# A change to a kernel

A Trainium2 kernel in raw Bass. Each change is traced through the code before it is run; then its result is given, and at the end why.

## The inputs

From the reference program:

~~~python
kernel_name = 'mk_decoder_preln_d1_seqx_r8_33bf95'
~~~

The reference program's inputs, by name, type and shape:

~~~text
x: float32 [16, 56, 256]
ctx_2048: float32 [16, 1500, 256]
L0_attn_W_Q: float32 [16, 256, 128]
L0_attn_W_K: float32 [16, 256, 128]
L0_attn_W_V: float32 [16, 256, 128]
L0_attn_W_O: float32 [16, 128, 256]
L0_attn_b_Q: float32 [16, 128]
L0_attn_b_K: float32 [16, 128]
L0_attn_b_V: float32 [16, 128]
L0_attn_b_O: float32 [256]
L0_xattn_ln_w: float32 [256]
L0_xattn_ln_b: float32 [256]
L0_xattn_wq: float32 [2048, 256]
L0_xattn_wq_scale: float32 []
L0_xattn_q_in_scale: float32 [256]
L0_xattn_wqx: float32 [2048, 256]
L0_xattn_wqx_scale: float32 []
L0_xattn_qx_in_scale: float32 [256]
L0_xattn_wk: float32 [1024, 256]
L0_xattn_wk_scale: float32 []
L0_xattn_k_in_scale: float32 [256]
L0_xattn_wv: float32 [1024, 256]
L0_xattn_wv_scale: float32 []
L0_xattn_v_in_scale: float32 [256]
L0_xattn_w_kv_x: float32 [2048, 256]
L0_xattn_qln_w: float32 [128]
L0_xattn_qln_b: float32 [128]
L0_xattn_kln_w: float32 [128]
L0_xattn_kln_b: float32 [128]
L0_xattn_qxln_w: float32 [128]
L0_xattn_qxln_b: float32 [128]
L0_xattn_kxln_w: float32 [128]
L0_xattn_kxln_b: float32 [128]
L0_xattn_wproj: float32 [256, 4096]
L0_xattn_proj_w_scale: float32 []
L0_xattn_proj_in_scale: float32 []
L0_xattn_proj_smooth: float32 [4096]
L0_ffn_norm_w: float32 [256]
L0_ffn_gate_w: float32 [16, 256]
L0_ffn_gate_b: float32 [16]
L0_ffn_w1: float32 [16, 512, 256]
L0_ffn_b1: float32 [16, 512]
L0_ffn_w2: float32 [16, 256, 256]
L0_ffn_b2: float32 [16, 256]
~~~

## The kernel

This version passes the check below. Parts that the changes do not touch are left out, as marked.

~~~python
from contextlib import ExitStack
import numpy as np
import concourse.bass as bass
from concourse import mybir
F32 = mybir.dt.float32
F32R = mybir.dt.float32r
BF16 = mybir.dt.bfloat16
U16 = mybir.dt.uint16
ALU = mybir.AluOpType
ACT = mybir.ActivationFunctionType
AX_X = mybir.AxisListType.X
B, S, C = 16, 56, 256
SC = 1500
NH, G, D = 16, 8, 128
HPG = NH // G
KC = C // 128
# ... lines 17 to 20 left out
CH = 512
TT_C, NT_C = 125, 12
E, I, TOPK = 16, 256, 4
# ... lines 24 to 28 left out
V_LNW, V_LNB, V_QS, V_KS, V_QXS, V_VS, V_NW = 0, 2, 4, 6, 8, 10, 12
V_QLW, V_QLB, V_KLW, V_KLB, V_QXLW, V_QXLB, V_KXLW, V_KXLB = 14, 15, 16, 17, 18, 19, 20, 21
V_SQ, V_SK, V_SQX, V_SV, V_SPW, V_SPI = 22, 23, 24, 25, 26, 27
# ... lines 32 to 44 left out
        self.sem = nc.alloc_semaphore(name)
# ... lines 46 to 66 left out
def normalise_phase(nc, k, mode):
    with Phase(nc) as ctx:
        ctx.callback(ctx.clear)
        def sb(name, shape, dt=F32):
            return ctx.enter_context(nc.sbuf_tensor(f"{mode}_{name}", shape, dt))
# ... lines 72 to 93 left out
        with nc.Block() as block:
# ... lines 95 to 102 left out
            def _(dve):
                link = Chain(dve, dve_step)
                def norm(r, dst, src, scale_only=False):
# ... lines 106 to 117 left out
                    dve.sem_inc(pow_in.sem, 1)
# ... lines 119 to 128 left out
                if mode == "attn":
                    norm(0, xn, k.x)
                    dve.sem_inc(normed.sem, 1)
# ... lines 132 to 134 left out
                elif mode == "xattn":
                    norm(0, xn, k.x)
                    norm(1, xn, xn)
                    dve.sem_inc(normed.sem, 1)
# ... lines 139 to 148 left out
                else:
                    norm(0, k.xh, k.x)
                    norm(1, xn, k.xh, scale_only=True)
                    dve.sem_inc(normed.sem, 1)
# ... lines 153 to 162 left out
            def _(act):
                for j in range(4):
# ... lines 165 to 170 left out
                    elif mode == "xattn":
                        ins = act.activation(dst, src, ACT.Identity, scale=k.vec[:, V_LNW + c:V_LNW + c + 1],
                                             bias=k.vec[:, V_LNB + c:V_LNB + c + 1])
                    else:
                        ins = act.mul(dst, src, k.vec[:, V_NW + c:V_NW + c + 1])
# ... lines 176 to 189 left out
def attention_phase(nc, k):
    NTC = 4
    NCH = 6
    NST = 2
    with Phase(nc) as ctx:
        ctx.callback(ctx.clear)
        def sb(name, shape, dt=F32):
            return ctx.enter_context(nc.sbuf_tensor(f"a_{name}", shape, dt))
        def bank(name, shape):
            return ctx.enter_context(nc.psum_tensor(f"a_{name}", shape, F32))
        def sig(name, per_unit=1):
            return Signal(nc, ctx, f"a_{name}", 2 * per_unit)
        w_raw = [sb(f"w_raw{j}", [128, KC, CH]) for j in range(NST)]
# ... lines 203 to 211 left out
        v = sb("v", [T2, HH, D])
# ... lines 213 to 224 left out
        w_loaded = [sig(f"w_loaded{j}") for j in range(NST)]
# ... lines 226 to 229 left out
        cosined, cross_done, tok_done = sig("cosined", NTC), sig("cross_done", NTC), sig("tok_done", NTC)
        turned, turned_read = sig("turned", NTC), sig("turned_read", NTC)
# ... lines 232 to 238 left out
        wait, there = pipe.wait, pipe.there
        def first(i, m):
            return isinstance(i, int) and i == 0 and m == 0
        with nc.Block() as block:
            @block.sync
            def _(sp):
                for c in range(2 * NCH):
                    if c >= NST:
                        old = c - NST
                        sp.wait_ge(w_lo_done[old // NCH].sem, old % NCH + 1)
                    sp.dma_start(w_raw[c % NST][:], k.d_attn_w[c // NCH, c % NCH]).then_inc(w_loaded[c % NST].sem, 16)
# ... lines 250 to 252 left out
            def weight_hi(act, c):
                act.wait_ge(w_loaded[c % NST].sem, 16 * (c // NST + 1))
                act.activation(w_hi[:, c], w_raw[c % NST][:], ACT.Copy).then_inc(w_hi_done.sem, 1)
            def weight_lo(eng, c):
                eng.wait_ge(w_hi_done.sem, c + 1)
                eng.tensor_tensor(w_lo[:, c], w_raw[c % NST][:], w_hi[:, c].bitcast(F32),
                                  ALU.subtract).then_inc(w_lo_done[c // NCH].sem, 1)
            @block.scalar
            def _(act):
                for c in range(NCH):
                    weight_hi(act, c)
                def body(i):
# ... lines 265 to 275 left out
                    def unturn(m, c):
# ... lines 277 to 280 left out
                        wait(act, turned, i, NTC * m + c + 1)
# ... lines 282 to 296 left out
                    for m in range(2):
# ... lines 298 to 312 left out
                        if first(i, m):
                            for c in range(NTC, NCH):
# ... lines 315 to 317 left out
            def _(pool):
                def body(i):
                    def cross(m, c):
# ... lines 321 to 323 left out
                        wait(pool, tok_done, i, NTC * m + c - 1)
                        src = biased[c % 2][:].rearrange("p (h e two) -> p h e two", h=4, two=2)
                        dst = crossed[c % 2][:].rearrange("p (h e two) -> p h e two", h=4, two=2)
                        sin = k.sin[:, 0:D // 2].unsqueeze(1).to_broadcast([T2, 4, D // 2])
                        nsin = k.sin[:, D // 2:D].unsqueeze(1).to_broadcast([T2, 4, D // 2])
                        pool.tensor_tensor(dst[:, :, :, 0], src[:, :, :, 1], nsin, ALU.mult)
                        pool.tensor_tensor(dst[:, :, :, 1], src[:, :, :, 0], sin, ALU.mult).then_inc(cross_done.sem, 1)
                        if first(i, m):
                            weight_lo(pool, NCH + c)
                    def weigh(m, s):
# ... lines 334 to 336 left out
                        pool.tensor_tensor(sc[s][:], sc[s][:], sm[:, s, :].unsqueeze(2).to_broadcast([T2, 4, T2]),
                                           ALU.mult).then_inc(weighed.sem, 1)
                    for m in range(2):
                        if m == 0 and there(i, 0):
                            wait(pool, xhi_done, i, 1)
                            pool.tensor_tensor(x_lo[:], k.xT[:, :, bass.ds(i * T2, T2)], x_hi[:].bitcast(F32),
                                               ALU.subtract).then_inc(xlo_done.sem, 1)
# ... lines 344 to 349 left out
                        if first(i, m):
                            for c in range(NTC, NCH):
# ... lines 352 to 354 left out
            def _(dve):
                dve.sem_inc(summed_read.sem, 1)
                for c in range(NCH):
                    weight_lo(dve, c)
                def body(i):
                    def add_bias(m, c, out):
                        wait(dve, projected, i, NCH * m + c + 1)
                        at = R_BQKV + (m * NCH + c) * CH
                        dve.tensor_tensor(out, pj[c % 2][:], k.rows[0:T2, at:at + CH], ALU.add).then_inc(bias_done.sem, 1)
                    def rotate(m, c):
# ... lines 365 to 368 left out
                        wait(dve, turned, i, NTC * m + c - 1)
                        cos = k.cos[:, :].unsqueeze(1).to_broadcast([T2, 4, D])
                        dve.tensor_tensor(tok[c % 2][:].rearrange("p (h e) -> p h e", h=4),
                                          biased[c % 2][:].rearrange("p (h e) -> p h e", h=4), cos,
                                          ALU.mult).then_inc(cosined.sem, 1)
                    def rotated(m, c):
                        if not there(i, m):
                            return
                        wait(dve, cosined, i, NTC * m + c + 1)
                        wait(dve, cross_done, i, NTC * m + c + 1)
                        dve.tensor_tensor(tok[c % 2][:], tok[c % 2][:], crossed[c % 2][:], ALU.add).then_inc(tok_done.sem, 1)
                    def values(m, s):
# ... lines 381 to 383 left out
                        add_bias(m, NTC + s, v[:, 4 * s:4 * s + 4, :].rearrange("p h e -> p (h e)"))
                    def mask(m, s):
# ... lines 386 to 389 left out
                        dve.tensor_tensor(sc[s][:], ps[s][:], k.cmask[:, :].unsqueeze(1).to_broadcast([T2, 4, T2]),
                                          ALU.mult).then_inc(masked.sem, 1)
                        wait(dve, masked, i, 2 * m + s + 1)
                        dve.tensor_reduce(mx[:, s, :], sc[s][:], AX_X, ALU.max,
                                          apply_absolute_value=True).then_inc(maxed.sem, 1)
                    def shift(m, s):
# ... lines 396 to 399 left out
                        dve.tensor_tensor(ab[s][:], ab[s][:], mx[:, s, :].unsqueeze(2).to_broadcast([T2, 4, T2]),
                                          ALU.subtract).then_inc(shifted.sem, 1)
                    def row_sums(m, s):
# ... lines 403 to 406 left out
                        dve.tensor_tensor(sc[s][:], ab[s][:], sg[s][:], ALU.mult).then_inc(sum_step.sem, 1)
                        wait(dve, sum_step, i, n + 1)
                        dve.tensor_reduce(sm[:, s, :], sc[s][:], AX_X, ALU.add,
                                          apply_absolute_value=True).then_inc(sum_step.sem, 1)
                        wait(dve, sum_step, i, n + 2)
                        dve.tensor_scalar(sm[:, s, :], sm[:, s, :], 1e-6, None, ALU.add).then_inc(sum_step.sem, 1)
                        wait(dve, sum_step, i, n + 3)
                        dve.reciprocal(sm[:, s, :], sm[:, s, :]).then_inc(inverted.sem, 1)
                    def add_up(m):
# ... lines 416 to 421 left out
                        dve.tensor_tensor(xp, po[:], xp, ALU.add).then_inc(summed_read.sem, 1)
# ... lines 423 to 442 left out
            def _(pe):
                def body(i):
                    def project(m, c):
                        if not there(i, m):
                            return
                        if isinstance(i, int) and i == 0:
                            pe.wait_ge(w_lo_done[m].sem, c + 1)
                        if m == 0 and c == 0:
                            wait(pe, xlo_done, i, 1)
                        wait(pe, bias_done, i, NCH * m + c - 1)
                        terms = [(x, w, kc) for kc in range(KC) for x, w in ((x_hi, w_hi), (x_hi, w_lo), (x_lo, w_hi))]
                        for n, (x, w, kc) in enumerate(terms):
                            ins = pe.matmul(pj[c % 2][:], x[:, kc, :], w[:, NCH * m + c, kc, :], start=n == 0,
                                            stop=n == len(terms) - 1)
                        ins.then_inc(projected.sem, 1)
                    def turn(m, c):
                        if not there(i, m):
                            return
                        wait(pe, tok_done, i, NTC * m + c + 1)
                        if c < 3:
                            wait(pe, turned_read, i, NTC * m + (c if c else -1))
                        else:
                            wait(pe, turned_read, i, NTC * m)
                            wait(pe, w_turned_read, i, 2 * m)
                        for h in range(4):
                            ins = pe.transpose(tp[c // 3][:, h, :], tok[c % 2][:, h * D:(h + 1) * D], k.ident[0:T2, 0:T2])
                        ins.then_inc(turned.sem, 1)
                    def turn_weights(m, s):
# ... lines 471 to 473 left out
                        if s == 0:
                            wait(pe, turned_read, i, NTC * (m + 1))
# ... lines 476 to 479 left out
                    def mix(m, s):
                        if not there(i, m):
                            return
                        wait(pe, w_turned_read, i, 2 * m + s + 1)
                        wait(pe, bias_done, i, NCH * (m + 1) if s else NCH * m + NTC + 1)
                        wait(pe, mixed_read, i, 2 * m + s)
                        for h in range(4):
                            ins = pe.matmul(pz[:, h, :], v[:, 4 * s + h, :], aT[s][:, h, :], start=True, stop=True)
                        ins.then_inc(mixed.sem, 1)
# ... lines 489 to 498 left out
                    def score(m):
                        if not there(i, m):
                            return
                        wait(pe, turned_read, i, NTC * (m + 1))
# ... lines 503 to 508 left out
                    for m in range(2):
                        if m == 0:
                            score(m - 1)
                        project(m, 0)
                        if m == 1:
                            score(m - 1)
                        project(m, 1)
                        sum_heads(m - 2, 0)
                        turn(m, 0)
                        project(m, 2)
                        project(m, 3)
# ... lines 520 to 522 left out
                        project(m, 4)
                        mix(m - 1, 0)
                        turn_weights(m - 1, 1)
                        turn(m, 2)
                        project(m, 5)
                        turn(m, 3)
                        mix(m - 1, 1)
# ... lines 530 to 532 left out
def xattn_phase(nc, k):
    NTC = 5
    NCH = 6
    NST = 3
    SRC = (0, 0, 1, 2, 2, 3)
    INS = (V_QS, V_QS, V_KS, V_QXS, V_QXS, V_VS)
    OUTS = (V_SQ, V_SQ, V_SK, V_SQX, V_SQX, V_SV)
    LNW = (V_QLW, V_QLW, V_KLW, V_QXLW, V_QXLW)
    with Phase(nc) as ctx:
        ctx.callback(ctx.clear)
        def sb(name, shape, dt=F32):
            return ctx.enter_context(nc.sbuf_tensor(f"b_{name}", shape, dt))
        def bank(name, shape):
            return ctx.enter_context(nc.psum_tensor(f"b_{name}", shape, F32))
        def sig(name, per_unit=1):
# ... lines 548 to 553 stand in the diff
        sq = [sb(f"sq{j}", [T2, CH]) for j in range(2)]
        ss = sb("ss", [T2, 4, 4])
        rs = sb("rs", [T2, 4, 4])
        mhalf = sb("mhalf", [T2, 4])
        tok = [sb(f"tok{j}", [T2, CH]) for j in range(2)]
        qkT = sb("qkT", [128, HH + 4, T2])
# ... lines 560 to 564 left out
        v = sb("v", [T2, 4, D])
# ... lines 566 to 573 left out
        pj = [bank(f"pj{j}", [T2, CH]) for j in range(3)]
        tp = [bank(f"tp{j}", [128, 4, T2]) for j in range(2)]
        ps = [bank(f"ps{j}", [T2, 4, T2]) for j in range(2)]
        pzb = bank("pz", [128, 512])
        pz = pzb[:, 0:4 * T2].rearrange("p (h t) -> p h t", h=4)
        pqb = pzb[0:T2, 4 * T2:4 * T2 + HH].rearrange("p (a g) -> p a g", a=HPG)
# ... lines 580 to 585 stand in the diff
        squared, sq_summed, vared, powed = sig("squared", NTC), sig("sq_summed", NTC), sig("vared", NTC), sig("powed", NTC)
        tok_done, turned, turned_read = sig("tok_done", NTC), sig("turned", NTC), sig("turned_read", NTC)
        qb_made, qb_done, qxs_done = sig("qb_made"), sig("qb_done"), sig("qxs_done")
        qx_hi_done, qx_lo_done, qx_stored = sig("qx_hi_done"), sig("qx_lo_done"), sig("qx_stored", 128)
        scored, masked, maxed, shifted = sig("scored", 2), sig("masked", 2), sig("maxed", 2), sig("shifted", 2)
        exped, row_summed, inverted, weighed = sig("exped", 2), sig("row_summed", 2), sig("inverted", 2), sig("weighed", 2)
# ... lines 592 to 596 left out
        wait, there = pipe.wait, pipe.there
        def first(i, m):
            return isinstance(i, int) and i == 0 and m == 0
        with nc.Block() as block:
            @block.sync
            def _(sp):
                for c in range(2 * NCH):
                    if c >= NST:
                        sp.wait_ge(w_lo_done.sem, c - NST + 1)
                    sp.dma_start(w_raw[c % NST][:], k.d_xattn_w[c // NCH, c % NCH]).then_inc(w_loaded[c % NST].sem, 16)
                def body(i):
                    def store_core(m):
# ... lines 609 to 612 left out
                        sp.sem_inc(dma_begun.sem, 1)
                        sp.dma_start(k.d_core[bass.ds(pair, 1), :, hh * HH:(hh + 1) * HH, :]
                                     .rearrange("a p h s -> p (a h) s"), cq[:]).then_inc(cq_stored.sem, 16)
                    def store_queries(m):
# ... lines 617 to 620 left out
                        sp.sem_inc(dma_begun.sem, 1)
                        wait(sp, qb_done, i, m + 1)
                        sp.sem_inc(dma_begun.sem, 1)
# ... lines 624 to 630 left out
                                             .rearrange("a s g -> (a s) g"),
                                             qb[b2 * S:(b2 + 1) * S, a, :]).then_inc(qx_stored.sem, 16)
                    for m in range(2):
                        store_queries(m - 1)
                        store_core(m - 1)
                pipe.run(sp, body)
# ... lines 637 to 646 stand in the diff
                    def square(m, c):
                        if not there(i, m):
                            return
                        wait(act, projected, i, NCH * m + c + 1)
                        wait(act, sq_summed, i, NTC * m + max(c - 1, 0))
                        act.activation(sq[c % 2][:], pj[c % 3][:], ACT.Square).then_inc(squared.sem, 1)
# ... lines 653 to 657 left out
                    def unturn(m, c):
                        if not there(i, m):
                            return
                        wait(act, turned, i, NTC * m + c + 1)
# ... lines 662 to 666 left out
                        act.activation(dst, tp[TP_OF[c]][:], ACT.Identity, scale=k.vec[:, LNW[c]:LNW[c] + 1],
                                       bias=k.vec[:, LNW[c] + 1:LNW[c] + 2]).then_inc(turned_read.sem, 1)
# ... lines 669 to 681 left out
                    def context_queries(m):
                        if not there(i, m):
                            return
                        wait(act, turned_read, i, NTC * (m + 1))
                        wait(act, qx_lo_done, i, m)
                        act.mul(qxs[:], qxT[:], k.vec[:, V_KXLW:V_KXLW + 1]).then_inc(qxs_done.sem, 1)
# ... lines 688 to 716 left out
            def weight_lo(pool, c):
                pool.wait_ge(w_hi_done.sem, c + 1)
                pool.tensor_tensor(w_lo[:, c], w_raw[c % NST][:], w_hi[:, c].bitcast(F32),
                                   ALU.subtract).then_inc(w_lo_done.sem, 1)
            @block.gpsimd
            def _(pool):
# ... lines 723 to 726 left out
                def body(i):
                    def power(m, c):
                        if not there(i, m):
                            return
                        wait(pool, vared, i, NTC * m + c + 1)
                        pool.tensor_tensor(rs[:, c % 4, :], ss[:, c % 4, :], mhalf[:], ALU.pow).then_inc(powed.sem, 1)
                    def weigh(m, s):
# ... lines 734 to 736 left out
                        pool.tensor_tensor(sc[s][:], sc[s][:], sm[:, s, :].unsqueeze(2).to_broadcast([T2, 4, T2]),
                                           ALU.mult).then_inc(weighed.sem, 1)
                    def queries_lo(m):
# ... lines 740 to 742 left out
                        pool.tensor_tensor(qx_lo[:], qxs[:], qx_hi[:].bitcast(F32), ALU.subtract).then_inc(qx_lo_done.sem, 1)
                    for m in range(2):
# ... lines 745 to 752 left out
                                weight_lo(pool, NCH + c)
                        power(m, 4)
                        queries_lo(m - 1)
                        if first(i, m):
                            for c in range(4, NCH):
                                weight_lo(pool, NCH + c)
                pipe.run(pool, body)
            def centre_weights(dve, c):
# ... lines 761 to 773 stand in the diff
                    dve.wait_ge(w_averaged.sem, c + 1 - c // NCH)
                    dve.tensor_tensor(heads, heads, w_mean[:].unsqueeze(2).to_broadcast([128, KC * 4, D]),
                                      ALU.subtract).then_inc(w_ready.sem, 1)
                else:
# ... lines 778 to 783 stand in the diff
                    def square_sums(m, c):
                        if not there(i, m):
                            return
                        n = NTC * m + c + 1
                        wait(dve, squared, i, n)
                        dve.tensor_reduce(ss[:, c % 4, :], sq[c % 2][:].rearrange("p (h e) -> p h e", h=4),
                                          AX_X, ALU.add).then_inc(sq_summed.sem, 1)
                        wait(dve, sq_summed, i, n)
                        dve.tensor_scalar(ss[:, c % 4, :], ss[:, c % 4, :], 1.0 / D, EPS, ALU.mult,
                                          ALU.add).then_inc(vared.sem, 1)
                    def normalise(m, c):
                        if not there(i, m):
                            return
                        wait(dve, powed, i, NTC * m + c + 1)
                        wait(dve, turned, i, NTC * m + c - 1 if c else NTC * m)
                        dve.tensor_tensor(tok[c % 2][:].rearrange("p (h e) -> p h e", h=4),
                                          pj[c % 3][:].rearrange("p (h e) -> p h e", h=4),
                                          rs[:, c % 4, :].unsqueeze(2).to_broadcast([T2, 4, D]),
                                          ALU.mult).then_inc(tok_done.sem, 1)
                        if first(i, m):
                            centre_weights(dve, NCH + c)
                    def shift(m, s):
# ... lines 806 to 810 left out
                        dve.tensor_tensor(sc[s][:], ps[s][:], k.bmask[:, :].unsqueeze(1).to_broadcast([T2, 4, T2]),
                                          ALU.add).then_inc(masked.sem, 1)
                        wait(dve, masked, i, n)
                        dve.tensor_reduce(mx[:, s, :], sc[s][:], AX_X, ALU.max).then_inc(maxed.sem, 1)
                        wait(dve, maxed, i, n)
                        dve.tensor_tensor(sc[s][:], sc[s][:], mx[:, s, :].unsqueeze(2).to_broadcast([T2, 4, T2]),
                                          ALU.subtract).then_inc(shifted.sem, 1)
                    def row_sums(m, s):
# ... lines 819 to 822 left out
                        dve.tensor_reduce(sm[:, s, :], sc[s][:], AX_X, ALU.add).then_inc(row_summed.sem, 1)
                        wait(dve, row_summed, i, n)
                        dve.reciprocal(sm[:, s, :], sm[:, s, :]).then_inc(inverted.sem, 1)
                    def smooth_output(m, s):
# ... lines 827 to 830 left out
                        smooth = k.rsm[:, h0:h0 + 4].unsqueeze(2).to_broadcast([128, 4, T2])
                        dve.tensor_tensor(y[s][:], pz, smooth, ALU.mult).then_inc(mixed_read.sem, 1)
# ... lines 833 to 845 left out
                    def offsets(m):
                        if not there(i, m):
                            return
                        wait(dve, qb_made, i, m + 1)
                        wait(dve, qx_stored, i, 128 * m)
                        dve.tensor_copy(qb[:], pqb).then_inc(qb_done.sem, 1)
# ... lines 852 to 860 stand in the diff
                        normalise(m, 1)
                        row_sums(m - 1, 1)
                        square_sums(m, 3)
                        normalise(m, 2)
                        square_sums(m, 4)
                        smooth_output(m - 1, 0)
# ... lines 867 to 875 left out
            def _(pe):
                def body(i):
                    def project(m, c):
                        if not there(i, m):
                            return
                        if isinstance(i, int) and i == 0:
                            pe.wait_ge(w_lo_done.sem, NCH * m + c + 1)
                        if m == 0 and c == 0:
                            wait(pe, xq_done, i, 1)
                        if c == 2:
                            wait(pe, v_done, i, m)
                        else:
                            wait(pe, tok_done, i, NTC * m + (c - 2 if c >= 3 else c - 1))
                        for n in range(2 * KC):
                            w = (w_hi, w_lo)[n % 2]
                            ins = pe.matmul(pj[c % 3][:], xq[:, SRC[c], n // 2, :], w[:, NCH * m + c, n // 2, :],
                                            start=n == 0, stop=n == 2 * KC - 1)
                        ins.then_inc(projected.sem, 1)
                    def turn(m, c):
                        if not there(i, m):
                            return
                        wait(pe, tok_done, i, NTC * m + c + 1)
                        if c == 3:
                            wait(pe, turned_read, i, NTC * m - 1)
                            wait(pe, w_turned_read, i, 2 * m)
                        else:
                            wait(pe, turned_read, i, NTC * m + (3 if c == 4 else c))
                        for h in range(4):
                            ins = pe.transpose(tp[TP_OF[c]][:, h, :], tok[c % 2][:, h * D:(h + 1) * D], k.ident[0:T2, 0:T2])
                        ins.then_inc(turned.sem, 1)
                    def turn_weights(m, s):
# ... lines 907 to 909 left out
                        if s == 0:
                            wait(pe, turned_read, i, NTC * m + 4)
# ... lines 912 to 915 left out
                    def mix(m, s):
                        if not there(i, m):
                            return
                        wait(pe, w_turned_read, i, 2 * m + s + 1)
                        wait(pe, v_done, i, m + 1)
                        wait(pe, mixed_read, i, 2 * m + s)
                        wait(pe, qb_done, i, m + 1)
                        for h in range(4):
                            ins = pe.matmul(pz[:, h, :], v[:, (4 * s + h) // HPG, :], aT[s][:, h, :], start=True, stop=True)
                        ins.then_inc(mixed.sem, 1)
                    def score(m):
                        if not there(i, m):
                            return
                        wait(pe, turned_read, i, NTC * m + 3)
# ... lines 930 to 935 left out
                    def offsets(m):
                        if not there(i, m):
                            return
                        wait(pe, turned_read, i, NTC * (m + 1))
                        wait(pe, mixed_read, i, 2 * m)
                        for h in range(HH):
                            ins = pe.matmul(pqb[:, h % HPG, h // HPG:h // HPG + 1], qxT[:, h, :],
                                            k.vec[:, V_KXLB:V_KXLB + 1], start=True, stop=True)
                        ins.then_inc(qb_made.sem, 1)
                    for m in range(2):
# ... lines 946 to 965 stand in the diff
    NS = G
    DT = 2 * TT_C
    ND = SC // DT
    PER = 4 * ND
    PC = 3
    NPC = NT_C // PC
    L_SCORE, L_TURN, L_MIX, L_OUT = 3, 4, 5, 6
    with Phase(nc) as ctx:
        ctx.callback(ctx.clear)
        def sb(name, shape, dt=F32):
            return ctx.enter_context(nc.sbuf_tensor(f"c_{name}", shape, dt))
        def sig(name, per=1):
            return Signal(nc, ctx, f"c_{name}", per)
        wk_hi = sb("wk_hi", [128, KC, G * D], F32R)
        wk_lo = sb("wk_lo", [128, KC, G * D], F32R)
        wv = sb("wv", [128, KC, G * D])
# ... lines 982 to 992 left out
        sq = [sb(f"sq{j}", [TT_C, 4, D]) for j in range(2)]
        kn = [sb(f"kn{j}", [TT_C, 4, D]) for j in range(2)]
# ... lines 995 to 1000 left out
        w_mean = sb("w_mean", [128, KC * G])
# ... lines 1002 to 1012 left out
        p_keys = [ctx.enter_context(nc.psum_tensor(f"c_keys{j}", [128, 4, D], F32)) for j in range(2)]
# ... lines 1014 to 1020 left out
        w_loaded, w_ready, w_hi_done, w_lo_done = sig("w_loaded"), sig("w_ready"), sig("w_hi_done"), sig("w_lo_done")
# ... lines 1022 to 1053 left out
        with nc.Block() as block:
            @block.sync
            def _(sp):
                for t in range(KC):
                    sp.dma_start(k.c_wraw[:, t], k.d_ctx_wk[:, t]).then_inc(w_loaded.sem, 16)
                sp.dma_start(wv[:], k.d_ctx_wv).then_inc(w_loaded.sem, 16)
                def body(b):
                    def load_T(d):
                        wait(sp, cT_lo_done, b, d - 2)
                        sp.sem_inc(dma_begun.sem, 1)
                        sp.dma_start(stageT[d % 3][:], k.d_ctxT[bass.ds(b, 1), :, :, d * DT:(d + 1) * DT]
                                     .rearrange("a k p t -> p (a k) t")).then_inc(stagedT[d % 3].sem, 16)
                    def load_C(p):
                        wait(sp, c_lo_done, b, p - 1)
                        sp.sem_inc(dma_begun.sem, 1)
                        sp.dma_start(stageC[p % 2][:], k.d_ctx[bass.ds(b, 1), :, PC * p:PC * (p + 1), :]
                                     .rearrange("a p j c -> (a p) j c")).then_inc(stagedC[p % 2].sem, 16)
                    def load_q(hf):
                        wait(sp, scored, b, 4 * hf + 4 - NS)
                        sp.sem_inc(dma_begun.sem, 1)
                        wait(sp, biased, b, 4 * hf + 4 - NS)
                        sp.sem_inc(dma_begun.sem, 1)
# ... lines 1076 to 1081 left out
                    def store(hf):
                        wait(sp, cq_done, b, 4 * hf + 4 - NS)
                        sp.sem_inc(dma_begun.sem, 1)
# ... lines 1085 to 1108 left out
            def _(act):
                act.wait_ge(w_ready.sem, 1)
                act.activation(wk_hi[:], k.c_wraw[:], ACT.Copy).then_inc(w_hi_done.sem, 1)
                def body(b):
# ... lines 1113 to 1146 left out
                    def mixture(m):
# ... lines 1148 to 1152 left out
                        act.mul(U[:], p_mix[0:QN, 0:C], rsum[:, m % 4:m % 4 + 1]).then_inc(U_done.sem, 1)
# ... lines 1154 to 1159 left out
                    def smoothed_output(m):
# ... lines 1161 to 1165 left out
                        for a in range(HPG):
                            ins = act.mul(y[:, a, :], out_at[:, a * S:(a + 1) * S], k.rsm[:, NH + n + a:NH + n + a + 1])
# ... lines 1168 to 1201 left out
            def _(pool):
# ... lines 1203 to 1205 left out
                pool.tensor_tensor(wk_lo[:], k.c_wraw[:], wk_hi[:].bitcast(F32), ALU.subtract).then_inc(w_lo_done.sem, 1)
                def body(b):
                    if not keys_in(b):
                        return
                    def split_T(d):
                        wait(pool, cT_hi_done, b, d + 1)
                        at = slice(d * DT, (d + 1) * DT)
                        pool.tensor_tensor(cT_lo[:, :, at], stageT[d % 3][:], cT_hi[:, :, at].bitcast(F32),
                                           ALU.subtract).then_inc(cT_lo_done.sem, 1)
                    def split_C(p):
                        wait(pool, c_hi_done, b, p + 1)
                        at = slice(PC * p, PC * (p + 1))
                        pool.tensor_tensor(c_lo[:, at, :], stageC[p % 2][:], c_hi[:, at, :].bitcast(F32),
                                           ALU.subtract).then_inc(c_lo_done.sem, 1)
# ... lines 1220 to 1241 left out
            def _(dve):
                prep = Chain(dve, prep_step)
                dve.wait_ge(w_loaded.sem, 48)
                heads = k.c_wraw[:].rearrange("p k (h e) -> p (k h) e", h=G)
                prep(dve.tensor_reduce(w_mean[:], heads, AX_X, ALU.add))
                prep(dve.tensor_scalar(w_mean[:], w_mean[:], 1.0 / D, None, ALU.mult))
                dve.tensor_tensor(heads, heads, w_mean[:].unsqueeze(2).to_broadcast([128, KC * G, D]),
                                  ALU.subtract).then_inc(w_ready.sem, 1)
                def body(b):
                    def key_sums(t):
                        wait(dve, squared, b, t + 1)
                        dve.tensor_reduce(ss[:, t % 4, :], sq[t % 2][:], AX_X, ALU.add).then_inc(r_step.sem, 1)
                        wait(dve, r_step, b, t + 1)
                        dve.tensor_scalar(ss[:, t % 4, :], ss[:, t % 4, :], 1.0 / D, EPS, ALU.mult, ALU.add).then_inc(vared.sem, 1)
                    def key_norm(t):
# ... lines 1257 to 1260 left out
                        dve.tensor_tensor(kn[t % 2][:], p_keys[t % 2][0:TT_C],
                                          rs[:, t % 4, :].unsqueeze(2).to_broadcast([TT_C, 4, D]),
                                          ALU.mult).then_inc(kn_done.sem, 1)
                    def key_lo(t):
# ... lines 1265 to 1268 left out
                        dve.tensor_tensor(kT_lo[:, q % 2, :, at], kturned, kT_hi[:, q % 2, :, at].bitcast(F32),
                                          ALU.subtract).then_inc(kT_lo_done.sem, 1)
                    def softmax_bias(m):
# ... lines 1272 to 1279 left out
                        dve.tensor_scalar(mx[:, one], mx[:, one], qb[:, g:g + 1], None, ALU.add).then_inc(b_step.sem, 1)
                        wait(dve, b_step, b, 2 * m + 2)
                        wait(dve, exped, b, m - 1)
                        dve.tensor_scalar(ebias[:, one], qb[:, g:g + 1], mx[:, one], SCALE, ALU.subtract,
                                          ALU.mult).then_inc(biased.sem, 1)
# ... lines 1285 to 1290 left out
                    def weights_lo(m, r):
# ... lines 1292 to 1295 left out
                        dve.tensor_tensor(PT_lo[m % 2][:, at, :], pturned, PT_hi[m % 2][:, at, :].bitcast(F32),
                                          ALU.subtract).then_inc(PT_lo_done.sem, 1)
# ... lines 1298 to 1332 left out
            def _(pe):
                pe.wait_ge(w_lo_done.sem, 1)
                pe.wait_ge(w_loaded.sem, 48)
                def body(b):
                    def keys(t):
# ... lines 1338 to 1341 left out
                        terms = [(x, w, kc) for kc in range(KC)
# ... lines 1343 to 1382 left out
                    def mix(m, r):
                        if not there(b, m):
                            return
                        wait(pe, PT_lo_done, b, 3 * m + r + 1)
                        if r == 0:
                            wait(pe, out_read, b, m)
                        if m == 0:
                            wait(pe, c_lo_done, b, r + 2)
                        for a in range(4):
                            j = 4 * r + a
                            for n, (x, w) in enumerate(((PT_hi, c_hi), (PT_hi, c_lo), (PT_lo, c_hi))):
                                ins = pe.matmul(p_mix[0:QN, 0:C], x[m % 2][:, j, :], w[:, j, :],
                                                start=j == 0 and n == 0, stop=j == NT_C - 1 and n == 2)
                        ins.then_inc(mixed.sem, 1)
# ... lines 1397 to 1432 left out
def project_phase(nc, k):
    CW = 4
    NCH = 2 * NH // CW
    with Phase(nc) as ctx:
        ctx.callback(ctx.clear)
        def sb(name, shape, dt=F32):
            return ctx.enter_context(nc.sbuf_tensor(f"d_{name}", shape, dt))
        def sig(name):
            return Signal(nc, ctx, f"d_{name}").sem
        w_raw = [sb(f"w_raw{j}", [128, CW, C]) for j in range(2)]
# ... lines 1443 to 1448 left out
        w_loaded, cat_loaded = [sig("w_loaded0"), sig("w_loaded1")], [sig("cat_loaded0"), sig("cat_loaded1")]
        w_hi_done, w_lo_done, cast, used = sig("w_hi_done"), sig("w_lo_done"), sig("cast"), sig("used")
        osc_done, summed, added = sig("osc_done"), sig("summed"), sig("added")
        with nc.Block() as block:
            @block.sync
            def _(sp):
                for c in range(NCH):
                    if c >= 2:
                        sp.wait_ge(w_lo_done, c - 1)
                    sp.dma_start(w_raw[c % 2][:], k.d_proj_w[:, CW * c:CW * (c + 1), :]).then_inc(w_loaded[c % 2], 16)
# ... lines 1459 to 1465 left out
            def _(act):
                for c in range(NCH):
                    act.wait_ge(w_loaded[c % 2], 16 * (c // 2 + 1))
                    if c >= 2:
                        act.wait_ge(used, c - 1)
                    act.activation(w_hi[c % 2][:], w_raw[c % 2][:], ACT.Copy).then_inc(w_hi_done, 1)
# ... lines 1472 to 1481 left out
            def _(dve):
                dve.tensor_tensor(osc[:], k.vec[:, V_SPI:V_SPI + 1], k.vec[:, V_SPW:V_SPW + 1], ALU.mult).then_inc(osc_done, 1)
                dve.wait_ge(osc_done, 1)
                for c in range(NCH):
                    dve.wait_ge(w_hi_done, c + 1)
                    dve.tensor_tensor(w_lo[c % 2][:], w_raw[c % 2][:], w_hi[c % 2][:].bitcast(F32),
                                      ALU.subtract).then_inc(w_lo_done, 1)
                for p in range(PAIRS):
                    dve.wait_ge(summed, p + 1)
                    dve.scalar_tensor_tensor(k.x[:, p, :], po[p][:], osc[0:T2, 0:1], k.x[:, p, :], ALU.mult,
                                             ALU.add).then_inc(added, 1)
# ... lines 1493 to 1508 left out
def gate_phase(nc, k):
    with Phase(nc) as ctx:
        ctx.callback(ctx.clear)
        def sb(name, shape, dt=F32):
            return ctx.enter_context(nc.sbuf_tensor(f"g_{name}", shape, dt))
        def sig(name, per=1, primed=0):
            return Signal(nc, ctx, f"g_{name}", per, primed)
# ... lines 1516 to 1534 left out
        with nc.Block() as block:
# ... lines 1536 to 1563 left out
            def _(dve):
# ... lines 1565 to 1584 left out
                dve.sem_inc(exped_in.sem, 1)
# ... lines 1586 to 1589 left out
                dve.tensor_tensor(k.gates[:], lg[:], best[:].unsqueeze(2).to_broadcast(bc), ALU.mult).then_inc(gated.sem, 1)
# ... lines 1591 to 1593 left out
                dve.sem_inc(g_copied.sem, 1)
                dve.wait_ge(biased.sem, 1)
                link(dve.tensor_tensor(k.x[:], pb[:].rearrange("t a b c -> t (a b) c"), k.x[:], ALU.add))
def expert_phase(nc, k):
# ... lines 1598 to 1601 left out
    with Phase(nc) as ctx:
        ctx.callback(ctx.clear)
        def sb(name, shape, dt=F32):
            return ctx.enter_context(nc.sbuf_tensor(f"e_{name}", shape, dt))
        def sig(name, per_unit=1):
            return Signal(nc, ctx, f"e_{name}", UN * per_unit)
# ... lines 1608 to 1623 left out
        py = [ctx.enter_context(nc.psum_tensor(f"e_py{j}", [T2, 2, C], F32)) for j in range(2)]
# ... lines 1625 to 1632 left out
        wait, there = pipe.wait, pipe.there
# ... lines 1634 to 1641 left out
        with nc.Block() as block:
# ... lines 1643 to 1682 left out
            def _(pool):
                def weights_lo(i, m):
                    j = m % 2
                    for n, (raw, hi, lo) in enumerate(((w1, w1_hi, w1_lo), (w2, w2_hi, w2_lo))):
                        wait(pool, w_hi_done, i, NW * m + n + 1)
                        pool.tensor_tensor(lo[j][:], raw[j][:], hi[j][:].bitcast(F32), ALU.subtract).then_inc(w_lo_done.sem, 1)
                weights_lo(0, 0)
                def body(i):
                    for m in range(UN):
                        for t in range(NI):
                            if there(i, m):
                                n = NI * m + t
                                wait(pool, act_hi_done, i, n + 1)
                                pool.tensor_tensor(act_lo[m % 2][:, t, :], act_f[t][:],
                                                   act_hi[m % 2][:, t, :].bitcast(F32), ALU.subtract).then_inc(act_lo_done.sem, 1)
# ... lines 1698 to 1701 left out
            def _(dve):
                dve.wait_ge(x_split.sem, 1)
                dve.tensor_tensor(x_lo[:], k.xT[:], x_hi[:].bitcast(F32), ALU.subtract).then_inc(x_done.sem, 1)
                dve.wait_ge(b_loaded.sem, 16)
                def body(i):
                    def gate_part(m, t):
# ... lines 1708 to 1712 left out
                        dve.tensor_scalar(a[t][:], ph[2 * t][:], bias, 7.0, ALU.add, ALU.min).then_inc(hid_read.sem, 1)
                    def linear_part(m, t):
# ... lines 1715 to 1719 left out
                        dve.tensor_scalar(bb[t][:], ph[2 * t + 1][:], bias, 7.0, ALU.add, ALU.min).then_inc(hid_read.sem, 1)
                        wait(dve, hid_read, i, 2 * n + 2)
                        dve.tensor_scalar(bb[t][:], bb[t][:], -7.0, 1.0, ALU.max, ALU.add).then_inc(clipped.sem, 1)
                        wait(dve, clipped, i, n + 1)
                        dve.tensor_tensor(bb[t][:], bb[t][:], a[t][:], ALU.mult).then_inc(gated.sem, 1)
# ... lines 1725 to 1792 left out
def decoder_layer(nc, d, out):
# ... lines 1794 to 1803 left out
    with ExitStack() as ctx:
        def sb(name, shape, dt=F32):
            return ctx.enter_context(nc.sbuf_tensor(name, shape, dt))
        k.x = sb("x", [T2, PAIRS, C])
        k.ident = sb("ident", [128, 128])
        k.vec = sb("vec", [128, NV])
# ... lines 1810 to 1854 left out
        with ExitStack() as third:
            k.c_wraw = third.enter_context(nc.sbuf_tensor("c_wraw", [128, KC, G * D], F32))
# ... lines 1857 to 1888 left out
def kernel(**inputs):
# ... lines 1890 to 1897 left out
    def heads(w):
# ... lines 1899 to 1907 left out
    vec = np.concatenate(
# ... lines 1909 to 1938 left out
~~~

## The check

Each version is built for the chip and then run in the instruction-level simulator with its race detector on. The run must end, and the outputs must be finite and agree with the reference within bounds. A version can fail by a data race, a semaphore race, a deadlock, NaN or inf, wrong values, a read of memory that it has not written, or a refusal by the build. The simulator fills memory that was never written with NaN and refuses most reads of bytes that still belong to an earlier tile.

## Change 1, to the kernel above

~~~diff
--- before.py
+++ after.py
@@ -548,6 +548,7 @@
             return Signal(nc, ctx, f"b_{name}", 2 * per_unit)
         w_raw = [sb(f"w_raw{j}", [128, KC, CH]) for j in range(NST)]
         w_mean = sb("w_mean", [128, KC * 4])
+        w_scale = sb("w_scale", [128, NCH, KC])
         w_hi = sb("w_hi", [128, 2 * NCH, KC, CH], F32R)
         w_lo = sb("w_lo", [128, 2 * NCH, KC, CH], F32R)
         xq = sb("xq_pair", [128, 4, KC, T2], F32R)
@@ -580,6 +581,7 @@
         TP_OF = (0, 0, 0, 1, 0)
         w_loaded = [sig(f"w_loaded{j}") for j in range(NST)]
         w_scaled, w_summed, w_averaged, w_ready = sig("w_scaled"), sig("w_summed"), sig("w_averaged"), sig("w_ready")
+        scale_done = sig("scale_done")
         w_hi_done, w_lo_done, half_set = sig("w_hi_done"), sig("w_lo_done"), sig("half_set")
         xq_done = Signal(nc, ctx, "b_xq_done")
         projected, v_done = sig("projected", NCH), sig("v_done")
@@ -637,10 +639,16 @@
                 wait(sp, qx_stored, PAIRS, 0)
                 wait(sp, cq_stored, PAIRS, 0)
             def weight_hi(act, c):
+                n = c % NCH
                 act.wait_ge(w_ready.sem, c + 1)
+                for kc in range(KC):
+                    ins = act.mul(w_raw[c % NST][:, kc], w_raw[c % NST][:, kc], w_scale[:, n, kc:kc + 1])
+                ins.then_inc(w_scaled.sem, 1)
+                act.wait_ge(w_scaled.sem, c + 1)
                 act.activation(w_hi[:, c], w_raw[c % NST][:], ACT.Copy).then_inc(w_hi_done.sem, 1)
             @block.scalar
             def _(act):
+                act.wait_ge(scale_done.sem, 1)
                 for c in range(NCH):
                     weight_hi(act, c)
                 def body(i):
@@ -761,13 +769,10 @@
                 n = c % NCH
                 dve.wait_ge(w_loaded[c % NST].sem, 16 * (c // NST + 1))
                 raw = w_raw[c % NST][:]
-                for kc in range(KC):
-                    ins = dve.tensor_scalar(raw[:, kc], raw[:, kc], k.vec[:, INS[n] + kc:INS[n] + kc + 1],
-                                            k.vec[:, OUTS[n]:OUTS[n] + 1], ALU.mult, ALU.mult)
-                ins.then_inc(w_scaled.sem, 1)
-                dve.wait_ge(w_scaled.sem, c + 1)
                 if n < NTC:
                     heads = raw.rearrange("p k (h e) -> p (k h) e", h=4)
+                    if c > 0:
+                        dve.wait_ge(w_ready.sem, c)
                     dve.tensor_reduce(w_mean[:], heads, AX_X, ALU.add).then_inc(w_summed.sem, 1)
                     dve.wait_ge(w_summed.sem, c + 1 - c // NCH)
                     dve.tensor_scalar(w_mean[:], w_mean[:], 1.0 / D, None, ALU.mult).then_inc(w_averaged.sem, 1)
@@ -778,6 +783,10 @@
                     dve.sem_inc(w_ready.sem, 1)
             @block.vector
             def _(dve):
+                for n in range(NCH):
+                    ins = dve.tensor_scalar(w_scale[:, n, :], k.vec[:, INS[n]:INS[n] + KC], k.vec[:, OUTS[n]:OUTS[n] + 1],
+                                            None, ALU.mult)
+                ins.then_inc(scale_done.sem, 1)
                 for c in range(NCH):
                     centre_weights(dve, c)
                 def body(i):
@@ -852,9 +861,9 @@
                     for m in range(2):
                         shift(m - 1, 0)
                         square_sums(m, 0)
-                        offsets(m - 1)
                         shift(m - 1, 1)
                         normalise(m, 0)
+                        offsets(m - 1)
                         square_sums(m, 1)
                         row_sums(m - 1, 0)
                         square_sums(m, 2)
@@ -946,20 +955,20 @@
                         project(m, 0)
                         turn(m - 1, 4)
                         project(m, 1)
+                        project(m, 2)
                         offsets(m - 1)
-                        project(m, 2)
                         turn(m, 0)
                         project(m, 3)
                         turn_weights(m - 1, 0)
+                        project(m, 4)
                         turn(m, 1)
-                        project(m, 4)
                         turn_weights(m - 1, 1)
                         turn(m, 2)
                         mix(m - 1, 0)
                         project(m, 5)
                         turn(m, 3)
+                        mix(m - 1, 1)
                         score(m)
-                        mix(m - 1, 1)
                 pipe.run(pe, body)
 def context_phase(nc, k):
     QN = HPG * S
~~~

### Trace

1. Hunks, in order.
- New SBUF tensor `w_scale` [128, 6, 2] fp32, 48 bytes a partition.
- New signal `scale_done`.
- ScalarE `weight_hi`: two in-place `act.mul` on `w_raw[c % 3]`, increment of and wait on `w_scaled`; a wait on `scale_done` first.
- VectorE `centre_weights`: the scaling and its `w_scaled` increment and wait are removed; `w_ready >= c` is added. Six `tensor_scalar` fill `w_scale`.
- VectorE body: `offsets(m - 1)` moves behind `normalise(m, 0)` (`qb`, `pqb`).
- TensorE body: `project(m, 2)` before `offsets(m - 1)`, `project(m, 4)` before `turn(m, 1)`, `mix(m - 1, 1)` before `score(m)`.

2. `w_scale`. Six VectorE writes to disjoint slices `[:, n, :]` from `k.vec`, fp32, all operands from partition 0, one pointer scalar; the same form as the printed `tensor_scalar(mx, mx, qb[...], None, ALU.add)`. `scale_done` is incremented on the sixth only. The Trainium skill, "PSUM — Partial Sum Buffer", states that the VectorE queue is strict FIFO and that an engine-attached increment fires on completion. ScalarE reads `w_scale[:, n, kc:kc+1]` behind `act.wait_ge(scale_done.sem, 1)`. All 12 columns are written before that line passes.

3. Values. Before: raw·in[p,kc]·out[p], then the mean over `e` subtracted per (kc, h). After: centring first, then the factor in·out. The factor is constant along `e` within a partition and kc, so s·(w − mean w) = s·w − mean(s·w). The difference is fp32 rounding. For n = 5 no centring is done and `weight_hi` still scales.

4. `w_raw` ordering. c = 0: DMA, `w_loaded[0] >= 16`, reduce, average, subtract with `w_ready` = 1, ScalarE passes `w_ready >= 1`, multiplies, `w_scaled` = 1, copies, `w_hi_done` = 1, GpSimd `weight_lo` reads the scaled raw. Is the slot reloaded early? The load for c = 3 waits `w_lo_done >= 1`, which follows all of these. c = 11: slot 2, `w_loaded[2] >= 64`, load behind `w_lo_done >= 9`. `w_scaled` now has ScalarE as its only incrementer, counts 1 to 12, if the left-out calls keep c ascending.

5. The removed `dve.wait_ge(w_scaled.sem, c + 1)` used to separate the subtract of c − 1 (reads `w_mean`) from the reduce of c (writes it). The new `w_ready >= c` takes over: c = 1 waits 1, the subtract of c = 0. c = 6 waits 6: five subtracts and the `dve.sem_inc` of c = 5.

6. Can the `dve.sem_inc(w_ready.sem, 1)` of c = 5 overtake the subtract of c = 4? The same page warns that a sequencer instruction waits for dispatch only, not completion. Before the change `w_scaled >= 6` stood between the two, and was met by a VectorE instruction issued after that subtract. Now only `w_loaded[2] >= 32` stands there. That load waits `w_lo_done >= 3`, so chunk 2 only, and can have landed already. Then `w_ready` can go 4 to 5 by the sequencer increment while the subtract on slot 1 still runs, and ScalarE's `w_ready >= 5` is met by either increment. The same holds at c = 11 against c = 10, with `normalise`-side code between them left out. The `c > 0` wait sits inside `if n < NTC` and does not cover the else branch. Line 777 onward shows only the `sem_inc` in that branch. This suspicion stays open.

7. TensorE order, `project(m, 2)`: waits `v_done >= m`, bank `pj[2]`, previous user chunk (m − 1, 5). In the first trip, at m = 0, it waits `w_lo_done >= 3`, produced by the prologues. `offsets(m - 1)` on TensorE now follows it; VectorE `offsets(m - 1)` waits `qb_made` after `normalise(m, 0)`, which needs `projected` for c = 0 and `turned >= 5m`, both earlier on TensorE. Who increments `v_done` is left out.

8. `project(m, 4)` before `turn(m, 1)`: waits `tok_done >= 5m + 2`, that is `normalise(m, 1)`, the reader of `pj[1]`. That one waits `powed >= 5m + 2` and `turned >= 5m`. On VectorE it stands behind `square_sums(m, 2)` (needs `project(m, 2)`, issued), `offsets(m - 1)` (TensorE `offsets` issued) and `row_sums(m - 1, 0)`. No cycle in a middle trip. `turn(m, 1)` waited on the same value 5m + 2 before.

9. First trip i = 0, m = 1, weights 6 to 11. `project(1, 4)` waits `w_lo_done >= 11`. `centre_weights(6 + c)` runs in `normalise(0, c)`; chunk 10 comes after `normalise(0, 4)`, which needs `turned >= 3`, given in m = 0. If `normalise(m − 1, 4)` precedes `turn(m - 1, 4)`, which waits `tok_done >= 5`, it is done before `project(1, 1)`. Chunk 11's call is left out. In m = 0, `project(0, 4)` needs `w_lo_done >= 5` from the prologue. ScalarE's body calls to `weight_hi` wait on the same `w_ready` values as before, so no new cross-engine cycle shows.

10. `mix(m - 1, 1)` before `score(m)`: waits `w_turned_read >= 2m`, `v_done >= m`, `mixed_read >= 2m − 1`, `qb_done >= m`. `turn_weights(m - 1, 1)` and `mix(m - 1, 0)` are issued earlier; `smooth_output(m - 1, 0)` follows `square_sums(m, 4)`, which needs `project(m, 4)`, issued. None needs `score(m)`. The waits of `score` on `ps` are left out.

11. Bank `pzb`, shared by `pz` and `pqb`. TensorE `offsets(m - 1)` waits `mixed_read >= 2(m − 1)`; VectorE copies after `qb_made`; `mix` waits `qb_done >= m`. The later copy is still covered by that wait. The next TensorE `offsets(m)` waits `mixed_read >= 2m`, VectorE instructions after the copy.

12. Semaphore values skipped by the reordering. `wait(dve, qx_stored, i, 128 * m)` counts DMA completions; the next stores wait `qb_done`, incremented by the copy itself, so moving it does not let later DMAs fill the count. Other signals, the DMA counts `w_loaded` and `cq_stored` apart, have one incrementing engine with in-order increments.

13. Back to step 6 with timing. Chunk 5's load needs `weight_lo(2)`, which needs subtract 2, two ScalarE multiplies, a copy of 1024 elements, a GpSimd subtract and a DMA of about 2 µs fixed cost. Chunk 4's load needs only `weight_lo(1)`. The ScalarE and GpSimd stages pace the stream, so load 5 probably lands after subtract 4 has finished. No semaphore chain links subtract 4 to load 5, though: load 5 depends on chunk 2 alone. The increments to 5 and 6 come from an engine instruction and a sequencer instruction with no ordering line, and ScalarE waits on exactly 5. The printed `dve.sem_inc(normed.sem, 1)` uses follow a `Chain`, whose code is left out.

14. Weighing. Values, space and the reorderings close on printed waits. The open fault is the unordered `sem_inc` on `w_ready` at c = 5 (step 6 has the same at c = 11), met in the prologue and present structurally on every schedule. It shows first as the wait `w_ready >= 5` that two increments can meet; a data race of `act.mul` on `w_raw[1]` against the subtract would follow from it. The forecast is a semaphore race, with a data-race report second and a pass possible if the simulator orders `sem_inc` behind the engine.

Verdict before the run: it fails with a semaphore race (chance of passing: 30 in 100).

### Result

The version failed with a semaphore race.

~~~text
SemaphoreRace: Activation (I-1924) waits for semaphore $110 b_w_ready >= 5, which can be met by DVE (I-2386) (incremented it to 5) and also by DVE (I-2388) (incremented it to 6): on hardware the wait may pass after either.
~~~

## Trying a fix

Step 6 found this fault. `b_w_ready` >= 5 is ScalarE's wait for chunk 4; I-2386, which makes 5, is the subtract of c = 4, and I-2388, which makes 6, is the `dve.sem_inc` of c = 5. The `else` branch needs its own wait on `w_ready`, which also covers c = 11.

~~~diff
--- before.py
+++ after.py
@@ -781,4 +781,5 @@
                                       ALU.subtract).then_inc(w_ready.sem, 1)
                 else:
+                    dve.wait_ge(w_ready.sem, c)
                     dve.sem_inc(w_ready.sem, 1)
             @block.vector
~~~

At c = 5 VectorE now waits for the completed subtract of c = 4 before it raises the count to 6; at c = 11 it waits for 11 in the same way. Every increment of `w_ready` is then ordered after the previous one. The wait asks only for earlier VectorE work, so it closes no cycle. What remains is a second fault in the reordered bodies, above all around left-out users of `v_done`, `scored` and `pj`; it seems less likely than a pass. Chance of passing: 85 in 100.

The patched version passed the check.

The run confirms that the added wait clears the reported race and that the reordered bodies pass with it; the patched version was not run on a chip. The patch cures the fault and keeps the whole change. It gives up only the chance for VectorE to go past the `sem_inc` while the previous subtract still runs, which the version before the change did not allow either. No run tested the wait at c = 11 alone.

## Why change 1 failed

The rule is in the Trainium skill, "PSUM — Partial Sum Buffer": a sequencer instruction waits only for dispatch of earlier instructions, not for their completion.

Before the change the same `sem_inc` stood behind `dve.wait_ge(w_scaled.sem, c + 1)`, met by VectorE instructions issued after the previous chunk's subtract.

A chip is exposed too: if load 5 lands early, `act.mul` rewrites `w_raw[1]` in place while the subtract still works on it (not run).

The trace in hindsight. Step 6 decided it, and it holds. Step 13 rightly put the missing ordering above its timing guess.

The result settles step 14's doubt: the checker does not order `sem_inc` behind the subtract, and what it reports is the semaphore, not a data race. The second place, c = 11 against c = 10, was not reported; the patched version has the wait there as well. It keeps the reorderings of steps 7 to 12. Steps 4, 7, 9 and 10, and step 6 on c = 11, rested partly on left-out lines, so step 14 says too much where it has the reorderings "close on printed waits". The last sentence of step 12 is too wide if it is read to cover `w_ready`, which is raised by engine instructions and also by a `sem_inc`.

To carry over. When a change removes a same-engine wait, check every branch for a bare `sem_inc` on a semaphore that an earlier engine instruction also raises with `.then_inc`. Where a consumer waits for a count that either increment can meet, the `sem_inc` must still be ordered after that instruction's completion, or after the consumer's wait that counts it; otherwise the consumer's count can be met by the wrong increment.
